# A change to a kernel

A Trainium2 kernel in Tile for eight cores. Each change is traced through the code before it is run; then its result is given, and at the end why.

## The inputs

From the reference program:

~~~python
kernel_name = 'mk_xattn_seq_d2_seqx_r4_a64215'
~~~

The reference program's inputs, by name, type and shape, before any split over the cores:

~~~text
x: bfloat16 [4, 1024, 256]
ctx_1024: bfloat16 [4, 77, 256]
fside_Bx16xSxS2_0: bfloat16 [4, 16, 1024, 77]
L0_xattn_Wq: bfloat16 [256, 256]
L0_xattn_bq: bfloat16 [256]
L0_xattn_Wk: bfloat16 [256, 256]
L0_xattn_bk: bfloat16 [256]
L0_xattn_Wv: bfloat16 [256, 256]
L0_xattn_bv: bfloat16 [256]
L0_xattn_W1: bfloat16 [256, 256]
L0_xattn_b1: bfloat16 [256]
L0_xattn_W2: bfloat16 [256, 256]
L0_xattn_b2: bfloat16 [256]
L0_xattn_W3: bfloat16 [256, 256]
L0_xattn_b3: bfloat16 [256]
L0_xattn_gamma: bfloat16 [1]
L1_xattn_wq: bfloat16 [256, 1024]
L1_xattn_bq: bfloat16 [1024]
L1_xattn_wk: bfloat16 [256, 1024]
L1_xattn_bk: bfloat16 [1024]
L1_xattn_wv: bfloat16 [256, 1024]
L1_xattn_bv: bfloat16 [1024]
L1_xattn_wo: bfloat16 [1024, 256]
L1_xattn_bo: bfloat16 [256]
L1_xattn_ln_g: bfloat16 [256]
L1_xattn_ln_b: bfloat16 [256]
~~~

## The kernel

This version passes the check below.

~~~python
import ml_dtypes
import numpy as np
import concourse.bass as bass
from concourse import mybir
from concourse.libnrt import PhysicalAddress, get_dma_mask_from_physical
BF = mybir.dt.bfloat16
F32 = mybir.dt.float32
AF = mybir.ActivationFunctionType
OP = mybir.AluOpType
AX = mybir.AxisListType
D = 256
J = 77
H = 16
NC = 10
JP = 80
CORES = 8
def input_shard_spec():
    return {
        "x": (("core_a", "core_b"), "hbm", None),
        "ctx_1024": (("core_a", "core_b"), None, None),
        "fside_Bx16xSxS2_0": (("core_a", "core_b"), None, "hbm", None),
    }
def _consts():
    p = np.arange(128)
    ident = np.eye(128, dtype=np.float32)
    ind = (p[:, None] // 8 == p[None, :] // 8).astype(np.float32)
    ones = np.ones((128, 128), np.float32)
    return np.concatenate([ident, 2 * ident, ind, ones], axis=1).astype(ml_dtypes.bfloat16)
def kernel(tc, ins, outs):
    nc = tc.nc
    out = outs[0]
    mm = nc.tensor.matmul
    V = nc.vector
    S = nc.scalar
    G = nc.gpsimd
    cst_np = _consts()
    cst_dram = nc.inline_tensor(cst_np)
    with (
        tc.tile_pool(name="w", bufs=1) as w,
        tc.tile_pool(name="ps", bufs=1, space=bass.MemoryType.PSUM) as ps,
    ):
        cst = w.tile([128, cst_np.shape[1]], BF, name="cst")
        I = cst[:, 0:128]
        I2 = cst[:, 128:256]
        IND = cst[:, 256:384]
        ONES = cst[:, 384:512]
        ctx = w.tile([J, D], BF, name="ctx")
        x_sb = w.tile([128, 4, D], BF, name="x_sb")
        Wq = w.tile([128, 2, D + 1], BF, name="Wq")
        Wk = w.tile([128, 2, D], BF, name="Wk")
        Wv = w.tile([128, 2, D], BF, name="Wv")
        Ws = [w.tile([128, 2, D], BF, name=f"W{i}") for i in (1, 2, 3)]
        rows = w.tile([1, 4096], BF, name="rows")
        braw = w.tile([128, H, 4 * J], BF, name="braw")
        bias = w.tile([128, 4, NC, H, 8], BF, name="bias")
        wq = w.tile([128, 2, 1024], BF, name="wq")
        wk = w.tile([128, 2, 1024], BF, name="wk")
        wv = w.tile([128, 2, 1024], BF, name="wv")
        wo = w.tile([128, 8, D], BF, name="wo")
        def r2(ap):
            return ap.rearrange("(c p) d -> p c d", p=128)
        x_in = ins["x"][0]
        b_in = ins["fside_Bx16xSxS2_0"][0]
        nc.sync.dma_start(out=Wk[:], in_=r2(ins["L0_xattn_Wk"]))
        S.dma_start(out=cst[:], in_=cst_dram[:, :])
        G.dma_start(out=Wq[:, :, D : D + 1], in_=ins["L0_xattn_bq"].rearrange("(c p o) -> p c o", p=128, o=1))
        nc.sync.dma_start(out=Wq[:, :, :D], in_=r2(ins["L0_xattn_Wq"]))
        S.dma_start(out=x_sb[:], in_=x_in.rearrange("(p t) d -> p t d", t=4))
        nc.sync.dma_start(out=ctx[:], in_=ins["ctx_1024"][0])
        nc.sync.dma_start(out=Wv[:], in_=r2(ins["L0_xattn_Wv"]))
        S.dma_start(out=Ws[0][:], in_=r2(ins["L0_xattn_W1"]))
        nc.sync.dma_start(out=Ws[1][:], in_=r2(ins["L0_xattn_W2"]))
        S.dma_start(out=Ws[2][:], in_=r2(ins["L0_xattn_W3"]))
        roff = {}
        off = 0
        for k, n in (
            ("L0_xattn_gamma", 1), ("L0_xattn_bv", 256), ("L0_xattn_b1", 256), ("L0_xattn_b2", 256), ("L0_xattn_b3", 256),
            ("L1_xattn_bq", 1024), ("L1_xattn_bv", 1024), ("L1_xattn_bo", 256),
            ("L1_xattn_ln_g", 256), ("L1_xattn_ln_b", 256),
        ):
            if k == "L0_xattn_bv":
                off = 256
            roff[k] = (off, n)
            G.dma_start(out=rows[0:1, off : off + n], in_=ins[k].rearrange("(o n) -> o n", o=1))
            off += n
        def row(k, a=0, n=None):
            o, m = roff[k]
            return rows[0:1, o + a : o + a + (m if n is None else n)]
        nc.sync.dma_start(out=wk[:], in_=r2(ins["L1_xattn_wk"]))
        nc.sync.dma_start(out=wq[:], in_=r2(ins["L1_xattn_wq"]))
        for g in range(2):
            hs = slice(8 * g, 8 * g + 8)
            nc.sync.dma_start(
                out=braw[:, hs, :].rearrange("p h (t j) -> p h t j", j=J),
                in_=b_in[hs].rearrange("h (p t) j -> p h t j", t=4),
            )
        nc.sync.dma_start(out=wv[:], in_=r2(ins["L1_xattn_wv"]))
        nc.sync.dma_start(out=wo[:], in_=r2(ins["L1_xattn_wo"]))
        V.memset(bias[:, :, NC - 1, :, 5:8], -30000.0)
        epsc = w.tile([128, 1], F32, name="epsc")
        V.memset(epsc[:], 1e-6)
        ev = [w.tile([128, 8, D], BF, name=f"ev{i}") for i in range(4)]
        y = [w.tile([128, D], BF, name=f"y{i}") for i in range(4)]
        for e in ev:
            G.memset(e[:], 0.0)
        kbd = w.tile([128, 8, 2, JP], BF, name="kbd")
        V.memset(kbd[:], 0.0)
        B = w.tile([128, 2, NC, 128], BF, name="B")
        Mp = w.tile([128, NC, D], BF, name="Mp")
        vbd = w.tile([128, 8, NC, 32], BF, name="vbd")
        V.memset(vbd[:], 0.0)
        def pst(shape, dt, tag="s", bufs=6):
            if tag == "a":
                tag, bufs = "s", 6
            elif tag == "s":
                bufs = 6
            return ps.tile(shape, dt, tag=tag, bufs=bufs, name=tag)
        cT_ps = pst([128, 2, 128], BF, "a", 3)
        for c in range(2):
            nc.tensor.transpose(cT_ps[:, c, :J], ctx[:, c * 128 : (c + 1) * 128], I[:J, :J])
        ctxTp = w.tile([128, 2, JP], BF, name="ctxTp")
        V.memset(ctxTp[:, :, J:], 0.0)
        V.tensor_copy(ctxTp[:, :, :J], cT_ps[:, :, :J])
        ctxT = ctxTp[:, :, :J]
        Gs = w.tile([128, 2, D + 1], BF, name="Gs")
        for m in range(2):
            g_ps = pst([128, 512], F32, "a", 3)
            for k in range(2):
                mm(g_ps[:, : D + 1], Wk[:, k, m * 128 : (m + 1) * 128], Wq[:, k, :], start=k == 0, stop=k == 1)
            S.copy(Gs[:, m, :], g_ps[:, : D + 1])
        A = w.tile([128, 2, J], BF, name="A")
        a_ps = pst([128, 3, 128], F32, "a", 3)
        for m in range(2):
            for k in range(2):
                mm(a_ps[:, m, :J], Gs[:, k, m * 128 : (m + 1) * 128], ctxT[:, k, :], start=k == 0, stop=k == 1)
        c0 = w.tile([1, J], BF, name="c0")
        for k in range(2):
            mm(a_ps[0:1, 2, :J], Gs[:, k, D : D + 1], ctxT[:, k, :], start=k == 0, stop=k == 1)
        V.tensor_copy(A[:], a_ps[:, 0:2, :J])
        V.tensor_copy(c0[:], a_ps[0:1, 2, :J])
        xT = w.tile([128, 2, 512], BF, name="xT")
        for c in range(2):
            x_ps = pst([128, 512], BF, "a", 3)
            for t in range(4):
                nc.tensor.transpose(x_ps[:, t * 128 : (t + 1) * 128], x_sb[:, t, c * 128 : (c + 1) * 128], I)
            if c == 0:
                V.tensor_copy(xT[:, c, :], x_ps[:])
            else:
                S.copy(xT[:, c, :], x_ps[:])
        e_ps = pst([128, 4, 128], F32, "a", 3)
        for t in range(4):
            for k in range(2):
                mm(e_ps[:, t, :J], xT[:, k, t * 128 : (t + 1) * 128], A[:, k, :], start=k == 0, stop=False)
            mm(e_ps[:, t, :J], ONES[0:1, :], c0[:], start=False, stop=True)
        nm0 = w.tile([128, 4], F32, name="nm0")
        V.tensor_reduce(nm0[:], e_ps[:, :, :J], axis=AX.X, op=OP.max, negate=True)
        P0 = w.tile([128, 4, J], BF, name="P0")
        l0 = w.tile([128, 4], F32, name="l0")
        r0 = w.tile([128, 4], F32, name="r0")
        for t in range(4):
            S.activation(P0[:, t, :], e_ps[:, t, :J], AF.Exp, bias=nm0[:, t : t + 1], accum_out=l0[:, t : t + 1])
        V.reciprocal(r0[:], l0[:])
        P0n = w.tile([128, 4, J], BF, name="P0n")
        V.tensor_tensor(P0n[:], P0[:], r0[:].unsqueeze(2).to_broadcast([128, 4, J]), OP.mult)
        pT_ps = pst([128, 512], BF, "a", 3)
        for t in range(4):
            nc.tensor.transpose(pT_ps[:J, t * 128 : (t + 1) * 128], P0n[:, t, :], I)
        P0T = w.tile([J, 512], BF, name="P0T")
        V.tensor_copy(P0T[:], pT_ps[:J, :])
        gb_ps = pst([128, 2, 256], F32, "a", 3)
        WsT = w.tile([128, 2, D], BF, name="WsT")
        for m in range(2):
            for o in range(2):
                for i in range(3):
                    mm(gb_ps[:, m, o * 128 : (o + 1) * 128], Ws[i][:, o, m * 128 : (m + 1) * 128], I, start=i == 0, stop=i == 2)
        S.copy(WsT[:], gb_ps[:])
        wvT_ps = pst([128, 2, D], BF, "a", 3)
        for m in range(2):
            for o in range(2):
                nc.tensor.transpose(wvT_ps[:, m, o * 128 : (o + 1) * 128], Wv[:, o, m * 128 : (m + 1) * 128], I)
        WvT = w.tile([128, 2, D], BF, name="WvT")
        V.tensor_copy(WvT[:], wvT_ps[:])
        h_ps = pst([128, 2, D], F32, "a", 3)
        for m in range(2):
            for k in range(2):
                mm(h_ps[:, m, :], Wv[:, k, m * 128 : (m + 1) * 128], WsT[:, k, :], start=k == 0, stop=k == 1)
        Hs = w.tile([128, 2, D], BF, name="Hs")
        S.copy(Hs[:], h_ps[:])
        col_ps = pst([128, 512], F32, "a", 3)
        mm(col_ps[:, 0:1], ONES[0:1, :], row("L0_xattn_gamma"), start=True, stop=True)
        for m in range(2):
            mm(col_ps[:, 1 + m : 2 + m], row("L0_xattn_bv", m * 128, 128), ONES[0:1, 0:1], start=True, stop=True)
        cols = w.tile([128, 3], F32, name="cols")
        V.tensor_copy(cols[:], col_ps[:, 0:3])
        gam = w.tile([128, 1], F32, name="gam")
        V.tensor_scalar(gam[:], cols[:, 0:1], 0.5, None, OP.mult)
        bvc = w.tile([128, 2], BF, name="bvc")
        V.tensor_copy(bvc[:], cols[:, 1:3])
        bs_ps = pst([128, 512], F32, "a", 3)
        for o in range(2):
            for k in range(2):
                mm(bs_ps[:, o : o + 1], WsT[:, k, o * 128 : (o + 1) * 128], bvc[:, k : k + 1], start=k == 0, stop=False)
            for i in (1, 2, 3):
                mm(bs_ps[:, o : o + 1], row(f"L0_xattn_b{i}", o * 128, 128), ONES[0:1, 0:1], start=False, stop=i == 3)
        bsc = w.tile([128, 2], F32, name="bsc")
        V.tensor_scalar(bsc[:], bs_ps[:, 0:2], 0.5, None, OP.mult)
        v_ps = pst([128, 2, D], F32, "a", 3)
        for k in range(2):
            mm(v_ps[:J, 0, :], ctxT[:, k, :], WvT[:, k, :], start=k == 0, stop=False)
        mm(v_ps[:J, 0, :], ONES[0:1, :J], row("L0_xattn_bv"), start=False, stop=True)
        for k in range(2):
            mm(v_ps[:J, 1, :], ctxT[:, k, :], Hs[:, k, :], start=k == 0, stop=k == 1)
        vg = w.tile([J, D], BF, name="vg")
        S.activation(vg[:], v_ps[:J, 0, :], AF.Copy, scale=gam[:J, :])
        vW = w.tile([J, D], BF, name="vW")
        V.tensor_copy(vW[:], v_ps[:J, 1, :])
        x1T = w.tile([128, 2, 512], BF, name="x1T")
        for m in range(2):
            s_ps = pst([128, 512], F32, "a", 3)
            mm(s_ps[:], vW[:, m * 128 : (m + 1) * 128], P0T[:], start=True, stop=True)
            o_ps = pst([128, 512], F32, "s", 3)
            mm(o_ps[:], vg[:, m * 128 : (m + 1) * 128], P0T[:], start=True, stop=True)
            th = w.tile([128, 512], BF, name="th", bufs=2)
            S.activation(th[:], s_ps[:], AF.Tanh, bias=bsc[:, m : m + 1], scale=0.5)
            u = w.tile([128, 512], BF, name="u", bufs=2)
            V.scalar_tensor_tensor(u[:], th[:], 1.0, o_ps[:], OP.add, OP.mult)
            V.tensor_tensor(x1T[:, m, :], u[:], xT[:, m, :], OP.add)
        for g in range(2):
            k_ps = pst([128, 4, J], F32, "a", 3)
            for q in range(4):
                hp = g * 4 + q
                for k in range(2):
                    mm(k_ps[:, q, :], wk[:, k, hp * 128 : (hp + 1) * 128], ctxT[:, k, :], start=k == 0, stop=k == 1)
            S.mul(kbd[0:64, g * 4 : g * 4 + 4, 0, :J], k_ps[0:64, :, :], 0.125)
            V.tensor_scalar(kbd[64:128, g * 4 : g * 4 + 4, 1, :J], k_ps[64:128, :, :], 0.125, None, OP.mult)
        wqT = w.tile([128, 8, D], BF, name="wqT")
        for g in range(2):
            q_ps = pst([128, 4, D], BF, "a", 3)
            for q in range(4):
                for c in range(2):
                    nc.tensor.transpose(q_ps[:, q, c * 128 : (c + 1) * 128], wq[:, c, (g * 4 + q) * 128 : (g * 4 + q + 1) * 128], I)
            if g == 0:
                V.tensor_copy(wqT[:, g * 4 : g * 4 + 4, :], q_ps[:])
            else:
                S.copy(wqT[:, g * 4 : g * 4 + 4, :], q_ps[:])
        n = 0
        for c in range(2):
            for p0 in (0, 3, 6):
                npair = min(3, 8 - p0)
                b_ps = pst([128, 3, 2, JP], F32, "s", 3)
                for i in range(npair):
                    mm(b_ps[:, i, :, :], wqT[:, p0 + i, c * 128 : (c + 1) * 128], kbd[:, p0 + i, :, :], start=True, stop=True)
                dst = B[:, c, :, 16 * p0 : 16 * (p0 + npair)].rearrange("p c (q j) -> p q c j", j=8)
                src = b_ps[:, :npair, :, :].rearrange("p a b (c j) -> p (a b) c j", j=8)
                if n % 2 == 0:
                    V.tensor_copy(dst, src)
                else:
                    S.copy(dst, src)
                n += 1
        bq_ps = pst([128, 512], F32, "a", 3)
        for p in range(8):
            mm(bq_ps[:, p : p + 1], row("L1_xattn_bq", p * 128, 128), ONES[0:1, 0:1], start=True, stop=True)
        bqr = w.tile([128, 8, 128], BF, name="bqr")
        S.activation(bqr[:], bq_ps[:, 0:8].unsqueeze(2).to_broadcast([128, 8, 128]), AF.Copy, scale=0.5)
        crep = w.tile([128, H, JP], BF, name="crep")
        for p0 in (0, 3, 6):
            npair = min(3, 8 - p0)
            c_ps = pst([128, 3, 2, JP], F32, "s", 3)
            for i in range(npair):
                mm(c_ps[:, i, :, :], bqr[:, p0 + i, :], kbd[:, p0 + i, :, :], start=True, stop=True)
            S.copy(crep[:, 2 * p0 : 2 * (p0 + npair), :], c_ps[:, :npair, :, :].rearrange("p a b j -> p (a b) j"))
        for t in range(4):
            tj = slice(t * J, t * J + 72)
            V.tensor_tensor(
                bias[:, t, 0:9, :, :].rearrange("p c h j -> p h c j"),
                braw[:, :, tj].rearrange("p h (c j) -> p h c j", j=8),
                crep[:, :, 0:72].rearrange("p h (c j) -> p h c j", j=8), OP.add,
            )
            V.tensor_tensor(bias[:, t, 9, :, 0:5], braw[:, :, t * J + 72 : t * J + J], crep[:, :, 72:J], OP.add)
        for g in range(2):
            k_ps = pst([128, 4, JP], F32, "a", 3)
            for q in range(4):
                hp = g * 4 + q
                for k in range(2):
                    mm(k_ps[:, q, :], wv[:, k, hp * 128 : (hp + 1) * 128], ctxTp[:, k, :], start=k == 0, stop=False)
                mm(k_ps[:, q, :], row("L1_xattn_bv", hp * 128, 128), ONES[0:1, :JP], start=False, stop=True)
            for par in range(2):
                for hh in range(2):
                    rs = slice(64 * hh, 64 * hh + 64)
                    co = 16 * par + 8 * hh
                    dst = vbd[rs, g * 4 + par : g * 4 + 4 : 2, :, co : co + 8].rearrange("p a c j -> p a c j")
                    src = k_ps[rs, par:4:2, :].rearrange("p a (c j) -> p a c j", j=8)
                    if hh == 0:
                        V.tensor_copy(dst, src)
                    else:
                        S.copy(dst, src)
        for c2 in range(NC // 2):
            m_ps = pst([128, 2, D], F32, "s", 3)
            for ci in range(2):
                for g in range(4):
                    for q in range(2):
                        mm(m_ps[32 * g : 32 * g + 32, ci, :], vbd[:, 2 * g + q, 2 * c2 + ci, :], wo[:, 2 * g + q, :], start=q == 0, stop=q == 1)
            if c2 % 2 == 0:
                V.tensor_copy(Mp[:, 2 * c2 : 2 * c2 + 2, :], m_ps[:])
            else:
                S.copy(Mp[:, 2 * c2 : 2 * c2 + 2, :], m_ps[:])
        ln_ps = pst([128, 512], F32, "a", 3)
        o, _ = roff["L1_xattn_ln_g"]
        mm(ln_ps[:], ONES[0:1, :], rows[0:1, o : o + 512], start=True, stop=True)
        lnp = w.tile([128, 2, D], F32, name="lnp")
        S.copy(lnp[:].rearrange("p a d -> p (a d)"), ln_ps[:])
        PT = w.tile([128, 4, NC, 128], BF, name="PT")
        PN = w.tile([128, 4, NC, 128], BF, name="PN")
        banks = ((0, 4), (4, 4), (8, 2))
        sp = {}
        lp = {}
        def tt(t):
            return slice(t * 128, t * 128 + 128)
        def scores(t):
            mx = []
            sp[t] = []
            for c0, n in banks:
                s_ps = pst([128, 4, 128], F32)
                sp[t].append(s_ps)
                for i in range(n):
                    for k in range(2):
                        mm(s_ps[:, i, :], B[:, k, c0 + i, :], x1T[:, k, tt(t)], start=k + i == 0, stop=False, skip_group_check=True)
                    mm(s_ps[:, i, :], bias[:, t, c0 + i, :, :].rearrange("p h j -> p (h j)"), I2, start=False, stop=True, skip_group_check=True)
                m = w.tile([128, 128], BF, name=f"mx{c0}", bufs=2)
                V.tensor_reduce(m[:], s_ps[:, :n, :].rearrange("p c t -> p t c"), axis=AX.X, op=OP.max)
                mx.append(m)
                if len(mx) > 1:
                    V.tensor_tensor(mx[0][:], mx[0][:], m[:], OP.max)
            return mx[0]
        def maxes(t, mx):
            mT = ps.tile([128, 128], BF, tag="l", bufs=1, name="mT")
            nc.tensor.transpose(mT[:], mx[:], I)
            nm = w.tile([128, H], BF, name="nm", bufs=2)
            V.tensor_reduce(nm[:], mT[:].rearrange("p (h j) -> p h j", j=8), axis=AX.X, op=OP.max, negate=True)
            nmx = w.tile([128, H, 8], BF, name="nmx", bufs=2)
            V.tensor_copy(nmx[:], nm[:].unsqueeze(2).to_broadcast([128, H, 8]))
            return nmx
        def exps(t, nmx):
            for b, (c0, n) in enumerate(banks):
                s_ps = sp[t][b]
                mm(
                    s_ps[:, :n, :], nmx[:].rearrange("p h j -> p (h j)"), I.unsqueeze(1).to_broadcast([128, n, 128]),
                    start=False, stop=True, skip_group_check=True,
                )
                S.activation(PT[:, t, c0 : c0 + n, :], s_ps[:, :n, :], AF.Exp)
        def sums(t):
            l_ps = ps.tile([128, 128], F32, tag="l", bufs=1, name="l_ps")
            for c in range(NC):
                mm(l_ps[:], IND, PT[:, t, c, :], start=c == 0, stop=c == NC - 1)
            R = w.tile([128, 128], BF, name="R", bufs=2)
            with nc.allow_low_precision(reason="bf16 probabilities"):
                V.reciprocal(R[:], l_ps[:])
            for c2 in range(0, NC, 5):
                V.tensor_tensor(
                    PN[:, t, c2 : c2 + 5, :], PT[:, t, c2 : c2 + 5, :],
                    R[:].unsqueeze(1).to_broadcast([128, 5, 128]), OP.mult,
                )
        def outs_(t):
            o_ps = ps.tile([128, D], F32, tag="o", bufs=1, name="o_ps")
            mm(o_ps[:], ONES[0:1, :], row("L1_xattn_bo"), start=True, stop=False)
            for k in range(2):
                mm(o_ps[:, k * 128 : (k + 1) * 128], x1T[:, k, tt(t)], I, start=False, stop=False)
            for c in range(NC):
                mm(o_ps[:], PN[:, t, c, :], Mp[:, c, :], start=False, stop=c == NC - 1)
            st = w.tile([128, 6], F32, name="st", bufs=2)
            V.bn_stats(st[:], o_ps[:])
            mv = w.tile([128, 2], F32, name="mv", bufs=2)
            V.bn_aggr(mv[:], st[:])
            lv = w.tile([128, 1], F32, name="lv", bufs=2)
            S.activation(lv[:], mv[:, 1:2], AF.Ln, bias=epsc[:])
            rstd = w.tile([128, 1], F32, name="rstd", bufs=2)
            S.activation(rstd[:], lv[:], AF.Exp, scale=-0.5)
            tmp = w.tile([128, D], F32, name="tmp", bufs=2)
            V.scalar_tensor_tensor(tmp[:], o_ps[:], mv[:, 0:1], lnp[:, 0, :], OP.subtract, OP.mult)
            V.scalar_tensor_tensor(y[t][:], tmp[:], rstd[:], lnp[:, 1, :], OP.mult, OP.add)
        ov = out.rearrange("b s d -> (b s) d").rearrange("(r p t) d -> t p r d", r=8, p=128)
        with tc.manual_schedule(engines={mybir.EngineType.PE}):
            mx = {}
            nmx = {}
            mx[0] = scores(0)
            mx[1] = scores(1)
            nmx[0] = maxes(0, mx[0])
            exps(0, nmx[0])
            nmx[1] = maxes(1, mx[1])
            sums(0)
            exps(1, nmx[1])
            for t in range(2, 4):
                mx[t] = scores(t)
                outs_(t - 2)
                sums(t - 1)
                nmx[t] = maxes(t, mx[t])
                exps(t, nmx[t])
            outs_(2)
            sums(3)
            outs_(3)
        with tc.collective(
            replica_groups=[list(range(8))], shared_outs=[e[:] for e in ev], sems=4
        ) as cc:
            for t in range(4):
                for arm in tc.SwitchCoreId([mybir.EngineType.Pool], n=128):
                    rank = arm.logical % 8
                    base = arm.logical - rank
                    if rank != 0:
                        tgt = PhysicalAddress.from_phys(_phys(base, arm), node_id=arm.node_id_4)
                        mask = get_dma_mask_from_physical(arm.pa.phys, _phys(base, arm))
                        cc.remote_dma(
                            ev[t][:, rank, :], y[t][:],
                            remote_sem=cc.sems[t], pid=tgt.pnc, routing_id=tgt.rid, dma_engine_mask=mask,
                        )
                    else:
                        if t == 0:
                            cc.wait_entry_barrier(synchronizes=[e[:] for e in ev])
                        inc = sum(
                            bin(get_dma_mask_from_physical(_phys(base + r, arm), _phys(base, arm))).count("1")
                            for r in range(1, 8)
                        )
                        cc.wait_inc(cc.sems[t], inc, acquire=[ev[t][:]])
                nc.sync.dma_start(out=ov[t][:, 0, :], in_=y[t][:])
                nc.sync.dma_start(out=ov[t][:, 1:8, :], in_=ev[t][:, 1:8, :])
def _phys(logical, arm):
    from concourse.libnrt import logical_to_physical_core_id
    return logical_to_physical_core_id(logical, arm.node_id_4, trn_type="TRN2")
~~~

## The check

Each version is built for the chip and then run in the instruction-level simulator with its race detector on. The run must end, and the outputs must be finite and agree with the reference within bounds. A version can fail by a data race, a semaphore race, a deadlock, NaN or inf, wrong values, a read of memory that it has not written, or a refusal by the build. The simulator fills memory that was never written with NaN and refuses most reads of bytes that still belong to an earlier tile. Tile gives a tile its slot at its first write; tiles of one tag take their slots in the order in which the code first writes them, while other ready work may be reordered; a deadlock over slots is found when the kernel is built.

## Change 1, to the kernel above

~~~diff
--- before.py
+++ after.py
@@ -97,24 +97,33 @@
         nc.sync.dma_start(out=wv[:], in_=r2(ins["L1_xattn_wv"]))
         nc.sync.dma_start(out=wo[:], in_=r2(ins["L1_xattn_wo"]))
         V.memset(bias[:, :, NC - 1, :, 5:8], -30000.0)
-        epsc = w.tile([128, 1], F32, name="epsc")
-        V.memset(epsc[:], 1e-6)
+        mhalf = w.tile([128, 1], F32, name="mhalf")
+        V.memset(mhalf[:], -0.5)
+        junk = w.tile([128, 512], BF, name="junk")
+        V.memset(junk[:], 0.0)
         ev = [w.tile([128, 8, D], BF, name=f"ev{i}") for i in range(4)]
         y = [w.tile([128, D], BF, name=f"y{i}") for i in range(4)]
         for e in ev:
             G.memset(e[:], 0.0)
-        kbd = w.tile([128, 8, 2, JP], BF, name="kbd")
-        V.memset(kbd[:], 0.0)
+        kbd = [w.tile([128, 4, 2, JP], BF, name=f"kbd{g}") for g in range(2)]
+        for g in range(2):
+            V.memset(kbd[g][:], 0.0)
         B = w.tile([128, 2, NC, 128], BF, name="B")
         Mp = w.tile([128, NC, D], BF, name="Mp")
-        vbd = w.tile([128, 8, NC, 32], BF, name="vbd")
-        V.memset(vbd[:], 0.0)
+        vbd = [w.tile([128, 4, NC, 32], BF, name=f"vbd{g}") for g in range(2)]
+        for g in range(2):
+            V.memset(vbd[g][:], 0.0)
         def pst(shape, dt, tag="s", bufs=6):
             if tag == "a":
                 tag, bufs = "s", 6
             elif tag == "s":
                 bufs = 6
             return ps.tile(shape, dt, tag=tag, bufs=bufs, name=tag)
+        order = tc.manual_schedule(engines={mybir.EngineType.PE})
+        order.__enter__()
+        for i in range(8):
+            wp = pst([128, 512], F32)
+            mm(wp[:], junk[:, :128], junk[:], start=True, stop=True)
         cT_ps = pst([128, 2, 128], BF, "a", 3)
         for c in range(2):
             nc.tensor.transpose(cT_ps[:, c, :J], ctx[:, c * 128 : (c + 1) * 128], I[:J, :J])
@@ -162,11 +171,6 @@
         V.reciprocal(r0[:], l0[:])
         P0n = w.tile([128, 4, J], BF, name="P0n")
         V.tensor_tensor(P0n[:], P0[:], r0[:].unsqueeze(2).to_broadcast([128, 4, J]), OP.mult)
-        pT_ps = pst([128, 512], BF, "a", 3)
-        for t in range(4):
-            nc.tensor.transpose(pT_ps[:J, t * 128 : (t + 1) * 128], P0n[:, t, :], I)
-        P0T = w.tile([J, 512], BF, name="P0T")
-        V.tensor_copy(P0T[:], pT_ps[:J, :])
         gb_ps = pst([128, 2, 256], F32, "a", 3)
         WsT = w.tile([128, 2, D], BF, name="WsT")
         for m in range(2):
@@ -214,6 +218,23 @@
         S.activation(vg[:], v_ps[:J, 0, :], AF.Copy, scale=gam[:J, :])
         vW = w.tile([J, D], BF, name="vW")
         V.tensor_copy(vW[:], v_ps[:J, 1, :])
+        pT_ps = pst([128, 512], BF, "a", 3)
+        for t in range(4):
+            nc.tensor.transpose(pT_ps[:J, t * 128 : (t + 1) * 128], P0n[:, t, :], I)
+        P0T = w.tile([J, 512], BF, name="P0T")
+        V.tensor_copy(P0T[:], pT_ps[:J, :])
+        for g in range(2):
+            k_ps = pst([128, 4, J], F32, "a", 3)
+            for q in range(4):
+                hp = g * 4 + q
+                for k in range(2):
+                    mm(k_ps[:, q, :], wk[:, k, hp * 128 : (hp + 1) * 128], ctxT[:, k, :], start=k == 0, stop=k == 1)
+            if g == 0:
+                S.mul(kbd[g][0:64, :, 0, :J], k_ps[0:64, :, :], 0.125)
+                S.mul(kbd[g][64:128, :, 1, :J], k_ps[64:128, :, :], 0.125)
+            else:
+                V.tensor_scalar(kbd[g][0:64, :, 0, :J], k_ps[0:64, :, :], 0.125, None, OP.mult)
+                V.tensor_scalar(kbd[g][64:128, :, 1, :J], k_ps[64:128, :, :], 0.125, None, OP.mult)
         x1T = w.tile([128, 2, 512], BF, name="x1T")
         for m in range(2):
             s_ps = pst([128, 512], F32, "a", 3)
@@ -225,14 +246,6 @@
             u = w.tile([128, 512], BF, name="u", bufs=2)
             V.scalar_tensor_tensor(u[:], th[:], 1.0, o_ps[:], OP.add, OP.mult)
             V.tensor_tensor(x1T[:, m, :], u[:], xT[:, m, :], OP.add)
-        for g in range(2):
-            k_ps = pst([128, 4, J], F32, "a", 3)
-            for q in range(4):
-                hp = g * 4 + q
-                for k in range(2):
-                    mm(k_ps[:, q, :], wk[:, k, hp * 128 : (hp + 1) * 128], ctxT[:, k, :], start=k == 0, stop=k == 1)
-            S.mul(kbd[0:64, g * 4 : g * 4 + 4, 0, :J], k_ps[0:64, :, :], 0.125)
-            V.tensor_scalar(kbd[64:128, g * 4 : g * 4 + 4, 1, :J], k_ps[64:128, :, :], 0.125, None, OP.mult)
         wqT = w.tile([128, 8, D], BF, name="wqT")
         for g in range(2):
             q_ps = pst([128, 4, D], BF, "a", 3)
@@ -249,7 +262,7 @@
                 npair = min(3, 8 - p0)
                 b_ps = pst([128, 3, 2, JP], F32, "s", 3)
                 for i in range(npair):
-                    mm(b_ps[:, i, :, :], wqT[:, p0 + i, c * 128 : (c + 1) * 128], kbd[:, p0 + i, :, :], start=True, stop=True)
+                    mm(b_ps[:, i, :, :], wqT[:, p0 + i, c * 128 : (c + 1) * 128], kbd[(p0 + i) // 4][:, (p0 + i) % 4, :, :], start=True, stop=True)
                 dst = B[:, c, :, 16 * p0 : 16 * (p0 + npair)].rearrange("p c (q j) -> p q c j", j=8)
                 src = b_ps[:, :npair, :, :].rearrange("p a b (c j) -> p (a b) c j", j=8)
                 if n % 2 == 0:
@@ -267,7 +280,7 @@
             npair = min(3, 8 - p0)
             c_ps = pst([128, 3, 2, JP], F32, "s", 3)
             for i in range(npair):
-                mm(c_ps[:, i, :, :], bqr[:, p0 + i, :], kbd[:, p0 + i, :, :], start=True, stop=True)
+                mm(c_ps[:, i, :, :], bqr[:, p0 + i, :], kbd[(p0 + i) // 4][:, (p0 + i) % 4, :, :], start=True, stop=True)
             S.copy(crep[:, 2 * p0 : 2 * (p0 + npair), :], c_ps[:, :npair, :, :].rearrange("p a b j -> p (a b) j"))
         for t in range(4):
             tj = slice(t * J, t * J + 72)
@@ -277,6 +290,11 @@
                 crep[:, :, 0:72].rearrange("p h (c j) -> p h c j", j=8), OP.add,
             )
             V.tensor_tensor(bias[:, t, 9, :, 0:5], braw[:, :, t * J + 72 : t * J + J], crep[:, :, 72:J], OP.add)
+        ln_ps = pst([128, 512], F32, "a", 3)
+        o, _ = roff["L1_xattn_ln_g"]
+        mm(ln_ps[:], ONES[0:1, :], rows[0:1, o : o + 512], start=True, stop=True)
+        lnp = w.tile([128, 2, D], F32, name="lnp")
+        S.copy(lnp[:].rearrange("p a d -> p (a d)"), ln_ps[:])
         for g in range(2):
             k_ps = pst([128, 4, JP], F32, "a", 3)
             for q in range(4):
@@ -288,27 +306,23 @@
                 for hh in range(2):
                     rs = slice(64 * hh, 64 * hh + 64)
                     co = 16 * par + 8 * hh
-                    dst = vbd[rs, g * 4 + par : g * 4 + 4 : 2, :, co : co + 8].rearrange("p a c j -> p a c j")
+                    dst = vbd[g][rs, par:4:2, :, co : co + 8]
                     src = k_ps[rs, par:4:2, :].rearrange("p a (c j) -> p a c j", j=8)
-                    if hh == 0:
+                    if g == 0:
                         V.tensor_copy(dst, src)
                     else:
                         S.copy(dst, src)
-        for c2 in range(NC // 2):
-            m_ps = pst([128, 2, D], F32, "s", 3)
-            for ci in range(2):
-                for g in range(4):
-                    for q in range(2):
-                        mm(m_ps[32 * g : 32 * g + 32, ci, :], vbd[:, 2 * g + q, 2 * c2 + ci, :], wo[:, 2 * g + q, :], start=q == 0, stop=q == 1)
-            if c2 % 2 == 0:
-                V.tensor_copy(Mp[:, 2 * c2 : 2 * c2 + 2, :], m_ps[:])
-            else:
-                S.copy(Mp[:, 2 * c2 : 2 * c2 + 2, :], m_ps[:])
-        ln_ps = pst([128, 512], F32, "a", 3)
-        o, _ = roff["L1_xattn_ln_g"]
-        mm(ln_ps[:], ONES[0:1, :], rows[0:1, o : o + 512], start=True, stop=True)
-        lnp = w.tile([128, 2, D], F32, name="lnp")
-        S.copy(lnp[:].rearrange("p a d -> p (a d)"), ln_ps[:])
+        def value_chunks(lo, hi):
+            for c2 in range(lo, hi):
+                m_ps = ps.tile([128, 2, D], F32, tag="ol"[c2 % 2], bufs=1, name="m_ps")
+                for ci in range(2):
+                    for g in range(4):
+                        for q in range(2):
+                            mm(m_ps[32 * g : 32 * g + 32, ci, :], vbd[g // 2][:, (2 * g + q) % 4, 2 * c2 + ci, :], wo[:, 2 * g + q, :], start=q == 0, stop=q == 1)
+                if c2 % 2 == 0:
+                    V.tensor_copy(Mp[:, 2 * c2 : 2 * c2 + 2, :], m_ps[:])
+                else:
+                    S.copy(Mp[:, 2 * c2 : 2 * c2 + 2, :], m_ps[:])
         PT = w.tile([128, 4, NC, 128], BF, name="PT")
         PN = w.tile([128, 4, NC, 128], BF, name="PN")
         banks = ((0, 4), (4, 4), (8, 2))
@@ -371,24 +385,26 @@
             V.bn_stats(st[:], o_ps[:])
             mv = w.tile([128, 2], F32, name="mv", bufs=2)
             V.bn_aggr(mv[:], st[:])
-            lv = w.tile([128, 1], F32, name="lv", bufs=2)
-            S.activation(lv[:], mv[:, 1:2], AF.Ln, bias=epsc[:])
             rstd = w.tile([128, 1], F32, name="rstd", bufs=2)
-            S.activation(rstd[:], lv[:], AF.Exp, scale=-0.5)
+            V.tensor_scalar(rstd[:], mv[:, 1:2], 1e-6, None, OP.add)
+            G.tensor_tensor(rstd[:], rstd[:], mhalf[:], OP.pow)
             tmp = w.tile([128, D], F32, name="tmp", bufs=2)
             V.scalar_tensor_tensor(tmp[:], o_ps[:], mv[:, 0:1], lnp[:, 0, :], OP.subtract, OP.mult)
             V.scalar_tensor_tensor(y[t][:], tmp[:], rstd[:], lnp[:, 1, :], OP.mult, OP.add)
         ov = out.rearrange("b s d -> (b s) d").rearrange("(r p t) d -> t p r d", r=8, p=128)
-        with tc.manual_schedule(engines={mybir.EngineType.PE}):
+        if True:
             mx = {}
             nmx = {}
             mx[0] = scores(0)
             mx[1] = scores(1)
             nmx[0] = maxes(0, mx[0])
+            value_chunks(0, 2)
             exps(0, nmx[0])
             nmx[1] = maxes(1, mx[1])
+            value_chunks(2, 4)
+            exps(1, nmx[1])
             sums(0)
-            exps(1, nmx[1])
+            value_chunks(4, 5)
             for t in range(2, 4):
                 mx[t] = scores(t)
                 outs_(t - 2)
@@ -398,6 +414,7 @@
             outs_(2)
             sums(3)
             outs_(3)
+        order.__exit__(None, None, None)
         with tc.collective(
             replica_groups=[list(range(8))], shared_outs=[e[:] for e in ev], sems=4
         ) as cc:
~~~

### Trace

1. Hunks in order.
   - Setup: `epsc` goes. `mhalf` [128,1] F32 and `junk` [128,512] BF come in. `kbd` and `vbd` become lists of two half-size tiles. A PE manual schedule opens here, followed by eight dummy matmuls into tag `s`.
   - The `pT_ps`/`P0T` block moves to after `vW`.
   - The key loop that fills `kbd` moves before `x1T`, with its engines split by `g`.
   - The `B` and `crep` matmuls index `kbd[(p0 + i) // 4][:, (p0 + i) % 4]`.
   - `ln_ps`/`lnp` move before the value loop.
   - The `vbd` evacuation splits engines by `g`. The `Mp` loop becomes `value_chunks`, on PSUM tags `o` and `l`.
   - `rstd` comes from a V add and a G `pow` instead of Ln and Exp.
   - The final PE order interleaves `value_chunks` and swaps `exps(1)` with `sums(0)`. The schedule closes by `order.__exit__`.

2. Names removed. `epsc` was read only by the `AF.Ln` line, which is deleted along with `lv`. The bare names `kbd` and `vbd` appear in the memsets, the key loop, the `B` and `crep` matmuls, the value loop and the `Mp` matmul; every one is re-indexed in the diff. No stale use is left.

3. Dummy matmuls. `V.memset(junk[:], 0.0)` writes all 512 columns before `mm(wp[:], junk[:, :128], junk[:], ...)`. The stationary is 128x128, the moving 128x512, and the output 512 fp32 = 2048 bytes, one bank. Trips 0 to 5 take the six `s` slots; trip 6 needs slot 0. Can it be freed when nobody reads `wp`? A tile's release depends on its accessors, and the only accessor is its own matmul, already earlier on PE. Trip 7 is alike, and `cT_ps` follows. The Trainium skill says matmuls start and complete in program order, so these writes to a reused bank cannot cross. The result is zero and unread.

4. Bits left by the dummies. The first matmul of each later tile in a bank has `start=True` or is a transpose. In `scores`, `start=k + i == 0` is true at i=0,k=0; on the PSUM rules of the Trainium skill that clears the bank's bits over all four quadrants, so regions i=1..3 overwrite on their first matmul and accumulate after. Stale bits from `wp` do not matter.

5. Moved `P0T`. Writer: `V.tensor_copy(P0T[:], pT_ps[:J, :])`, now after `vW`. First readers: the `s_ps` and `o_ps` matmuls in the `x1T` loop, still later in the text. The blocks in between (`gb_ps`, `wvT_ps`, `h_ps`, `col_ps`, `bs_ps`, `v_ps`) do not name it. Order holds.

6. Fixed PE order in the first section: can PE block on a slot whose release needs a later PE instruction? Every `s` tile there is filled, then evacuated by V or S from data already computed. For `x1T` at m=0, `o_ps` is released by `u`, which needs `th`, which needs `s_ps`, `bsc` and `o_ps`, all earlier on PE. `vg` needs `gam`, from `col_ps`, earlier. At most two or three tiles are live. No cycle appears.

7. `kbd` fill. g=0: S writes `kbd[0][0:64, :, 0, :J]` from `k_ps[0:64]`, shapes [64,4,77] on both sides, then partitions 64:128 into index 1. g=1 is the same on V. PSUM source, SBUF destination, legal for both engines. Columns 77..79 and the off-diagonal halves stay zero from the V memset, which Tile orders as a write after write. Read side: p0=0 gives pairs 0,1,2 → `kbd[0]` 0..2; p0=3 gives 3 → `kbd[0]`[3], and 4,5 → `kbd[1]`[0],[1]; p0=6 gives 6,7 → `kbd[1]`[2],[3]. Old pair index `g*4+q` matches throughout.

8. `vbd` fill. `vbd[g][rs, par:4:2, :, co : co + 8]` is [64,2,10,8]; `k_ps[rs, par:4:2, :]` rearranged is [64,2,10,8]. g=0 goes to V, g=1 to S. Read: g=0 takes `vbd[0]` 0,1; g=1 takes 2,3; g=2 takes `vbd[1]` with (4+q)%4 = 0,1; g=3 takes 2,3. That equals the old `2 * g + q`. `wo` keeps index 0..7.

9. `lnp` moved earlier reads `rows[0:1, o : o + 512]`. ln_g and ln_b are the last two appended, adjacent at 256 each, loaded by G DMAs near the top. The reused name `o` is not read by `outs_`.

10. PSUM space. Tag `s` 6, `l` 1, `o` 1: eight banks. `m_ps` [128,2,256] F32 is 2048 bytes, still one bank, under the literal tags `"ol"[c2 % 2]`. Nothing grows past a bank.

11. Does the one-slot use of `l` and `o` close a cycle? PE order on `l`: mT(0), chunk 1, mT(1), chunk 3, l_ps(0), l_ps(1), mT(2), l_ps(2), mT(3), l_ps(3). Each needs the former's reader: V reduce for mT, S copy for odd chunks, V reciprocal for l_ps. Chunk 1's copy waits only on its matmuls. On `o`: chunks 0, 2, 4 (V copies), then o_ps(0) to o_ps(3), whose last readers are `bn_stats` and `tmp`; neither needs a later PE instruction.

12. `s` during the main phase. scores(0) and scores(1) hold all six. Nothing between them and scores(2) asks for `s`, since `value_chunks` avoids that tag. scores(2) needs sp[0], released by Exp(0) after `exps(0)`; scores(3) needs sp[1], after `exps(1)`, now earlier than before. `outs_(0)` reads all five `Mp` chunks; chunk 4 is issued before it in text. `sums(0)` follows `exps(0)`. Two-buffer tags (`nmx`, `R`, `mx*`) are never three deep.

13. Accumulation in `m_ps`: q=0 starts, q=1 adds, per quadrant g; ci=1's start clears bits only after ci=0's group in that quadrant ended. Full K=128 means one row tile, so no row-tile conflict.

14. `rstd`. V writes variance + 1e-6, then `G.tensor_tensor(rstd[:], rstd[:], mhalf[:], OP.pow)`. All operands are SBUF fp32 [128,1], so the ban on GpSimd touching PSUM is met. In place, each lane reads its own element. Is `pow` accepted there? The Trainium skill does not say; this stays an open risk. The base is at least 1e-6, so no NaN, and x^-0.5 equals exp(-0.5 ln x). V's final `scalar_tensor_tensor` reads `rstd` after G by a tracked dependency. The Pool remote sends come after and wait on `y`.

15. Schedule object. `order` keeps the manager alive, entered before the first PE instruction and exited before `tc.collective`; the old code used the same call in a `with`. All PE work is inside.

16. Weighing: no ordering, index or slot fault emerges. The riskiest new access is `m_ps` on the single-slot `o`/`l` tags, closed by the copies into `Mp`, which depend on nothing later on PE. The remaining doubt is builder acceptance of `OP.pow` on GpSimd. A pass is expected.

Verdict before the run: it passes the check (chance of passing: 86 in 100).

### Result

The version passed the check.

## Why change 1 passed

A near version deadlocked:

~~~text
concourse.bass_interp.DeadlockException: Deadlock detected!
Tile s_573 (needed by I-574, InstMatmult from kernel.py::321) is waiting for a slot of tag 's' (without tag= or offset=, a tile's tag is its name) of pool 'ps' (bufs=6); all of that tag's slots are held by s_485, s_500, s_516, s_526, s_541, s_557.
If the tiles on a line above must be live at the same time, raise bufs= for their tag or give some of them another tag.
Core 0, ins I-575, InstMatmult from kernel.py::321 deadlocked waiting for instruction I-574, InstMatmult from kernel.py::321 to start in instruction I-575
[cut]
~~~

From that version to this one:

~~~diff
--- before.py
+++ after.py
@@ -315,5 +315,5 @@
         def value_chunks(lo, hi):
             for c2 in range(lo, hi):
-                m_ps = pst([128, 2, D], F32, "s", 3)
+                m_ps = ps.tile([128, 2, D], F32, tag="ol"[c2 % 2], bufs=1, name="m_ps")
                 for ci in range(2):
                     for g in range(4):
~~~

The riskiest place is `value_chunks(0, 2)`, issued on a manually ordered PE between `maxes(0, mx[0])` and `exps(0, nmx[0])`. `scores(0)` and `scores(1)` each take three tiles of tag `s`, so all 6 slots are full. The first of them can be freed only after `exps(0)`, whose matmul accumulates into `sp[0]` and whose `AF.Exp` reads it last.

The line `m_ps = ps.tile([128, 2, D], F32, tag="ol"[c2 % 2], bufs=1, name="m_ps")` keeps the chunks off that tag. Chunks 0, 2, 4 use `o` and chunks 1, 3 use `l`. Their holders are released by a copy into `Mp`, the reduce of `mT`, the reciprocal of `l_ps` or, for `o_ps`, `bn_stats` and `tmp`, none of which needs later PE work.

The near version had `pst([128, 2, D], F32, "s", 3)`, and `pst` forces `bufs = 6`. Its message shows `s_573` wanting a slot while six `s` tiles hold them all. The hunk below the message opens at line 315 with `def value_chunks`, so line 321 is the chunk's `mm` and `s_573` is an `m_ps` tile. PE had passed `scores(0)` and `scores(1)` by then and none of their six tiles could be freed, so the six holders are the score tiles and `s_573` is the first chunk. `exps(0)` stood behind that matmul in PE order.

The slot rule comes from the message and the statement on Tile under the check, and the order from `tc.manual_schedule`. The earlier kernel also put `m_ps` on `s`, but ran that loop before any `scores` call.

The trace in hindsight. The forecast was right. Step 12 decided it ("`value_chunks` avoids that tag"), with step 11, whose `l` and `o` orders recount correctly.

Step 6 is false in "At most two or three tiles are live": two `x1T` trips alone can hold four, `s_ps` and `o_ps` twice, and the tag allows six. It also lists `o_ps` among the needs of `th`; `th` reads `s_ps` and `bsc`, and `u` is what reads `o_ps`. Its "Every `s` tile there is filled, then evacuated" leaves out the eight `wp` tiles, which nothing reads, as step 3 says. No cycle follows, since each release needs only earlier PE work.

Step 14 left open whether `OP.pow` is accepted on GpSimd; the pass settles that for the build and simulator, with the chip not run.

To carry over. When matmuls are moved into a manually ordered PE stream, count the slots of their PSUM tag already held at that point, and if all are held, check that there is a holder whose release needs no matmul placed later in that stream.
